# Hand-over from the routing phase to the expert phase: SP's waits on the row scatters

A Trainium2 kernel in raw Bass, reviewed for correctness before it was run.

## The reference

~~~python
import numpy as np
import jax
import jax.numpy as jnp
def _softmax(x, axis=-1):
    return jax.nn.softmax(x, axis=axis)
def _gelu(x):
    return jax.nn.gelu(x, approximate=True)
def _silu(x):
    return jax.nn.silu(x)
def _sigmoid(x):
    return jax.nn.sigmoid(x)
def _layernorm(x, axis=-1, eps=1e-05):
    m = jnp.mean(x, axis=axis, keepdims=True)
    v = jnp.var(x, axis=axis, keepdims=True)
    return (x - m) / jnp.sqrt(v + eps)
def _scatter_add(tgt, idx, src, axis=0):
    return tgt.at[idx].add(src)
def _segment_sum(src, seg, n):
    return jax.ops.segment_sum(src, seg, n)
kernel_name = 'mk_xattn_ffn_d1_seqx_r4_8e1ab7'
def setup_inputs(seed: int=0):
    np.random.seed(seed)
    _w = jnp.asarray
    def _rec_inputs():
        import jax
        import jax.numpy as jnp
        _rk = jax.random.key(seed)
        x = 4.136e-05 + 0.9999 * jax.random.normal(jax.random.fold_in(_rk, 1), (64, 256, 256), jnp.float32)
        _lenS = 256 - jax.random.randint(jax.random.fold_in(_rk, 7), (64,), 0, max(1, 256 // 4) + 1, jnp.int32)
        _lenS2 = 120 - jax.random.randint(jax.random.fold_in(_rk, 8), (64,), 0, max(1, 120 // 4) + 1, jnp.int32)
        _ctx_1024P = jax.random.normal(jax.random.fold_in(_rk, 11), (64, 16, 256), jnp.float32)
        _ctx_1024c = jax.random.dirichlet(jax.random.fold_in(_rk, 511), 0.3 * jnp.ones((16,), jnp.float32), (64, 120))
        _ctx_1024t = jnp.einsum('bsk,bkd->bsd', _ctx_1024c, _ctx_1024P)
        _ctx_1024t = _ctx_1024t * jax.lax.rsqrt(jnp.mean(jnp.square(_ctx_1024t)) + 1e-12) * 0.953939
        ctx_1024 = 7.22013e-05 + 1.00017 * (_ctx_1024t + 0.3 * jax.random.normal(jax.random.fold_in(_rk, 611), (64, 120, 256), jnp.float32))
        return (x, ctx_1024)
    x, ctx_1024 = _rec_inputs()
    def _L0_xattn_setup():
        import jax, jax.numpy as jnp
        import numpy as np
        D_MODEL = 256
        N_HEADS = 16
        D_HEAD = D_MODEL // N_HEADS
        LN_EPS = 1e-05
        def layer_norm(x, gamma, beta):
            mu = jnp.mean(x, axis=-1, keepdims=True)
            var = jnp.mean(jnp.square(x - mu), axis=-1, keepdims=True)
            return (x - mu) * jax.lax.rsqrt(var + LN_EPS) * gamma + beta
        key = jax.random.key(seed)
        ks = jax.random.split(key, 8)
        B, T = (4, 512)
        s = 1.0 / np.sqrt(D_MODEL)
        return {'encoder_seq': jax.random.normal(ks[0], (B, T, D_MODEL), jnp.float32), 'decoder_seq': jax.random.normal(ks[1], (B, T, D_MODEL), jnp.float32), 'Wq': jax.random.normal(ks[2], (D_MODEL, D_MODEL), jnp.float32) * s, 'bq': jnp.zeros((D_MODEL,), jnp.float32), 'Wk': jax.random.normal(ks[3], (D_MODEL, D_MODEL), jnp.float32) * s, 'bk': jnp.zeros((D_MODEL,), jnp.float32), 'Wv': jax.random.normal(ks[4], (D_MODEL, D_MODEL), jnp.float32) * s, 'bv': jnp.zeros((D_MODEL,), jnp.float32), 'ln_gamma': jnp.ones((D_MODEL,), jnp.float32), 'ln_beta': jnp.zeros((D_MODEL,), jnp.float32)}
    _L0_xattn_all = _L0_xattn_setup()
    _L0_xattn_in = {k: v for k, v in _L0_xattn_all.items() if k in ('Wq', 'bq', 'Wk', 'bk', 'Wv', 'bv', 'ln_gamma', 'ln_beta')}
    del _L0_xattn_all
    def _L0_ffn_setup():
        import jax, jax.numpy as jnp
        import numpy as np
        B, S, H, E = (2, 512, 256, 16)
        key = jax.random.key(seed)
        k0, k1, k2, k3 = jax.random.split(key, 4)
        tokens = jax.random.normal(k0, (B, S, H), dtype=jnp.float32)
        gate_w = jax.random.normal(k1, (E, H), dtype=jnp.float32) * H ** (-0.5)
        expert_w = jax.random.normal(k2, (E, H, H), dtype=jnp.float32) * H ** (-0.5)
        expert_b = jax.random.normal(k3, (E, H), dtype=jnp.float32) * 0.01
        return {'tokens': tokens, 'gate_w': gate_w, 'expert_w': expert_w, 'expert_b': expert_b}
    _L0_ffn_all = _L0_ffn_setup()
    _L0_ffn_in = {k: v for k, v in _L0_ffn_all.items() if k in ('gate_w', 'expert_w', 'expert_b')}
    del _L0_ffn_all
    return {'x': x, 'ctx_1024': ctx_1024, 'L0_xattn_Wq': _L0_xattn_in['Wq'], 'L0_xattn_bq': _L0_xattn_in['bq'], 'L0_xattn_Wk': _L0_xattn_in['Wk'], 'L0_xattn_bk': _L0_xattn_in['bk'], 'L0_xattn_Wv': _L0_xattn_in['Wv'], 'L0_xattn_bv': _L0_xattn_in['bv'], 'L0_xattn_ln_gamma': _L0_xattn_in['ln_gamma'], 'L0_xattn_ln_beta': _L0_xattn_in['ln_beta'], 'L0_ffn_gate_w': _L0_ffn_in['gate_w'], 'L0_ffn_expert_w': _L0_ffn_in['expert_w'], 'L0_ffn_expert_b': _L0_ffn_in['expert_b']}
def reference(x, ctx_1024, L0_xattn_Wq, L0_xattn_bq, L0_xattn_Wk, L0_xattn_bk, L0_xattn_Wv, L0_xattn_bv, L0_xattn_ln_gamma, L0_xattn_ln_beta, L0_ffn_gate_w, L0_ffn_expert_w, L0_ffn_expert_b):
    import jax
    import jax.numpy as jnp
    def _L0_xattn_ref(encoder_seq, decoder_seq, Wq, bq, Wk, bk, Wv, bv, ln_gamma, ln_beta):
        import jax, jax.numpy as jnp
        import numpy as np
        D_MODEL = 256
        N_HEADS = 16
        D_HEAD = D_MODEL // N_HEADS
        LN_EPS = 1e-05
        def layer_norm(x, gamma, beta):
            mu = jnp.mean(x, axis=-1, keepdims=True)
            var = jnp.mean(jnp.square(x - mu), axis=-1, keepdims=True)
            return (x - mu) * jax.lax.rsqrt(var + LN_EPS) * gamma + beta
        B, T_dec, _ = decoder_seq.shape
        T_enc = encoder_seq.shape[1]
        q = (decoder_seq @ Wq.T + bq).reshape(B, T_dec, N_HEADS, D_HEAD)
        k = (encoder_seq @ Wk.T + bk).reshape(B, T_enc, N_HEADS, D_HEAD)
        v = (encoder_seq @ Wv.T + bv).reshape(B, T_enc, N_HEADS, D_HEAD)
        scale = 1.0 / np.sqrt(D_HEAD)
        kv = jnp.einsum('bthd,bthe->bhde', k, v)
        att = jnp.einsum('bqhd,bhde->bqhe', q, kv) * scale
        att = att.reshape(B, T_dec, D_MODEL)
        return layer_norm(att + decoder_seq, ln_gamma, ln_beta)
    def _L0_ffn_ref(tokens, gate_w, expert_w, expert_b):
        import jax, jax.numpy as jnp
        import numpy as np
        B, S, H, E = (2, 512, 256, 16)
        b, s, h = tokens.shape
        logits = jnp.einsum('bsh,eh->bse', tokens, gate_w)
        weights = jax.nn.softmax(logits, axis=-1)
        top2_w, top2_idx = jax.lax.top_k(weights, 2)
        flat = tokens.reshape(b * s, h)
        flat_w = top2_w.reshape(b * s, 2)
        flat_idx = top2_idx.reshape(b * s, 2)
        y = jax.nn.relu(jnp.einsum('nh,edh->ned', flat, expert_w) + expert_b[None, :, :])
        sel = jnp.take_along_axis(y, flat_idx[:, :, None], axis=1)
        out = jnp.sum(sel * flat_w[:, :, None], axis=1)
        return out.reshape(b, s, h)
    x = x + _L0_xattn_ref(ctx_1024, _layernorm(x, axis=-1), L0_xattn_Wq, L0_xattn_bq, L0_xattn_Wk, L0_xattn_bk, L0_xattn_Wv, L0_xattn_bv, L0_xattn_ln_gamma, L0_xattn_ln_beta)
    x = x + _L0_ffn_ref(_layernorm(x, axis=-1), L0_ffn_gate_w, L0_ffn_expert_w, L0_ffn_expert_b)
    return x
_drawn_inputs = setup_inputs
def setup_inputs(seed=0):
    import zlib
    import numpy as np
    out = dict(_drawn_inputs(seed))
    spreads = {'L0_xattn_bq': (0.0, 0.1),
     'L0_xattn_bk': (0.0, 0.1),
     'L0_xattn_bv': (0.0, 0.1),
     'L0_xattn_ln_gamma': (1.0, 0.2),
     'L0_xattn_ln_beta': (0.0, 0.1)}
    factors = {'L0_ffn_expert_b': 38.448}
    for name, (base, spread) in spreads.items():
        noise = np.random.default_rng([zlib.crc32(name.encode()), seed]).standard_normal(out[name].shape)
        drawn = base * np.exp(spread * noise) if base else spread * noise
        out[name] = jnp.asarray(drawn.astype(out[name].dtype))
    for name, factor in factors.items():
        out[name] = (out[name] * factor).astype(out[name].dtype)
    return out
~~~

## The kernel before

This version deadlocked:

~~~text
DeadlockException: Deadlock detected!
simulate(): machine quiescent with 41 timeline(s) still parked — deadlock:
  core 0 I-1635: parked on SemWait { wait: SyncWait { sync_type: semaphore, id: 198, ant_name: Some("pad_rows_written1"), wait_mode: sem_ge_imm, wait_value: Some(256), wait_reg: None }, receive_overhead_ns: 8 }
  core 0 I-3229: parked on DeviceAcquire { device: Engine { engine: PE, component: WAIT_STAGE }, role: OTHER, parts: DeviceParts { mask: 65535, mode: 0 } }
  core 0 I-3229: parked on SemWait { wait: SyncWait { sync_type: semaphore, id: 203, ant_name: Some("row_pair_loaded0"), wait_mode: sem_ge_imm, wait_value: Some(32), wait_reg: None }, receive_overhead_ns: 29 }
  core 0 I-3230: parked on DeviceAcquire { device: Engine { engine: PE, component: WAIT_STAGE }, role: OTHER, parts: DeviceParts { mask: 65535, mode: 0 } }
  core 0 I-3231: parked on DeviceAcquire { device: Engine { engine: PE, component: WAIT_STAGE }, role: OTHER, parts: DeviceParts { mask: 65535, mode: 0 } }
  core 0 I-3232: parked on DeviceAcquire { device: Engine { engine: PE, component: WAIT_STAGE }, role: OTHER, parts: DeviceParts { mask: 65535, mode: 0 } }
  core 0 I-3234: parked on DeviceAcquire { device: Engine { engine: PE, component: WAIT_STAGE }, role: OTHER, parts: DeviceParts { mask: 65535, mode: 0 } }
  core 0 I-3235: parked on DeviceAcquire { device: Engine { engine: PE, component: WAIT_STAGE }, role: OTHER, parts: DeviceParts { mask: 65535, mode: 0 } }
[cut]
~~~

Parts that the change does not touch are left out, as marked.

~~~python
from contextlib import ExitStack
import concourse.bass as bass
from concourse import mybir
F32 = mybir.dt.float32
F32R = mybir.dt.float32r
BF16 = mybir.dt.bfloat16
I32 = mybir.dt.int32
U32 = mybir.dt.uint32
ALU = mybir.AluOpType
ACT = mybir.ActivationFunctionType
AX_X = mybir.AxisListType.X
P = 128
NB, S, D = 64, 256, 256
SC = 120
NH = 16
E = 16
NT = S // P
KC = D // P
TOK = NB * S
SCALE = (D // NH) ** -0.5
EPS = 1e-5
W0_COL, W1_COL, S_COL, ID_COL, POS_COL, RANK_COL, E0_COL, E1_COL = range(D, D + 8)
ROW = D + 8
FULL = D + ROW
PAD = P
REGION = TOK + 2 * PAD
TILES = TOK // P + E
SPARE = E // 2 * REGION
ROWS = SPARE + E * P
PAD_ID = TOK
OUT_ROWS = TOK + P
DUMP = TILES * P + P
U = 8
LEAD, LOOPS = 12, (NB - 4 - 12) // U
V = 16
PAIRS = V // 2
TRIPS = TILES // V
WE_PIECES = 8
RB = 4
LOG_EXP_SET = 6
class Batch:
# ... lines 42 to 47 left out
    def exists(self, low=0):
        return self.i is not None or low <= self.c < NB
    def times(self, k, plus=0):
        n = k * self.c + plus
# ... lines 52 to 86 left out
def build(nc, x, ctx_t, wkv_t, wq_t, gate_t, we_t, bkv, be, bq, gamma, beta, out):
    bins = [nc.dram_tensor("bins0", [ROWS, ROW], F32, kind="Internal").ap(),
            nc.dram_tensor("bins1", [DUMP + P, FULL], F32, kind="Internal").ap()]
    bkv_dram = nc.dram_tensor("bkv_dram", [3, 2 * D], BF16, kind="Internal").ap()
    be_dram = nc.dram_tensor("be_dram", [3, E * D], BF16, kind="Internal").ap()
    def parts_as_rows(dram):
        return dram.rearrange("n (p m) -> p n m", p=P)
    with ExitStack() as ctx:
        def sb(name, shape, dt=F32):
            return ctx.enter_context(nc.sbuf_tensor(name, shape, dt))
        def ps(name, shape, dt=F32):
            return ctx.enter_context(nc.psum_tensor(name, shape, dt))
        def sem(name):
            return ctx.enter_context(nc.semaphore(name))
# ... lines 101 to 153 left out
        top = sb("top", [P, NT, 8])
        top_i = sb("top_i", [P, NT, 8], U32)
        gaps = sb("gaps", [P, NT, E + 1])
        exps = sb("exps", [P, NT, E + 1])
        sums = sb("sums", [P, NT])
        inverse = sb("inverse", [P, NT])
        onehot = sb("onehot", [P, 2, NT, 2, E], BF16)
        picked = sb("picked", [P, NT * 2, E])
        ends = sb("ends", [P, 2, E])
        counts = sb("counts", [P, 2, E])
        pad_at = sb("pad_at", [P, 2, E], I32)
        cnt_i = sb("cnt_i", [P, 2, E], I32)
        tiles_i = sb("tiles_i", [P, 2, E], I32)
        tiles_f = sb("tiles_f", [P, 2, E])
        scan = sb("scan", [P, 2, 2, E])
        shift = sb("shift", [P, 2, E + 1])
        delta = sb("delta", [P, 2, E])
        reached = sb("reached", [P, 2, 2, E])
        reached_d = sb("reached_d", [P, 2, 2, E])
        found = sb("found", [P, 2, 2, 2])
        table = sb("table", [8, P], I32)
        base1 = sb("base1", [P, E])
        marks = sb("marks", [P, 2, 8, E])
        base_of = sb("base_of", [P, 8])
        row_in = sb("row_in", [P, V, FULL])
        row_flat = row_in[:].rearrange("p v r -> p (v r)")
        wkv = row_flat[:, 0:4 * D].rearrange("p (c n) -> p c n", c=KC)
        be_rows = row_flat[:, 4 * D:4 * D + E * D // 2].bitcast(BF16)
        put_at = sb("put_at", [P, V], I32)
        row_head = sb("row_head", [P, RB, 2, KC, P], F32R)
        row_rest = sb("row_rest", [P, RB, 2, KC, P], F32R)
        y = xh[:].rearrange("p a t d -> p (a t) d")[:, 0:V]
        ps_ht = ps("ps_ht", [P, KC, NT, P])
        ps_kv = ps("ps_kv", [P, 2 * D])
        ps_q = [ps(f"ps_q{n}", [P, 512]) for n in range(KC)]
        ps_mg = ps("ps_mg", [P, 512])
        ps_att = ps("ps_att", [P, NT, D])
        ps_h2t = ps("ps_h2t", [P, KC, NT, P])
        ps_rank = ps("ps_rank", [P, 512])
        ktv = ps_mg[:, 0:D]
        logits = ps_mg[:, D:D + NT * E].rearrange("p (t e) -> p t e", e=E)
        rank = ps_rank[:, 0:NT * 2 * E].rearrange("p (t c e) -> p t c e", t=NT, e=E)
        ps_rt = [ps_ht, ps_h2t] + [b[:].rearrange("p (t c n) -> p t c n", t=2, c=KC) for b in (ps_mg, ps_rank)]
        ps_y = [ps_att] + [b[:].rearrange("p (t d) -> p t d", t=2) for b in (ps_q[1], ps_kv, ps_q[0])]
        YB = len(ps_y)
        ps_fold = ps_ht[:].rearrange("p c t n -> p (c t n)")
        s_w = [sem(f"weights{n}_loaded") for n in range(4)]
        s_we = [sem(f"expert_weights_loaded{n}") for n in range(WE_PIECES)]
        s_whead = sem("weight_heads_ready")
        s_wrest = sem("weight_rests_ready")
        s_wsum = sem("weight_column_sums_ready")
        s_fold = sem("weights_with_bias_ready")
        s_gsum = sem("gate_column_sums_ready")
        s_gfold = sem("gate_weights_centred")
        s_be_in = sem("expert_bias_loaded")
        s_const = sem("pool_constants_made")
        s_step = sem("pool_step_done")
        s_passed = [sem(f"passed_by_{n}") for n in ("dve", "pool")]
        s_zero = sem("zeros_made")
        s_split = sem("bias_split_step")
        s_kvb = sem("kv_bias_rows_placed")
        s_eb = sem("expert_bias_rows_placed")
        s_kvd = sem("kv_bias_parts_in_dram")
        s_ebd = sem("expert_bias_parts_in_dram")
        s_init = sem("dram_fill_written")
        s_rank0 = sem("rank_started")
        s_x = [sem(f"x_loaded{n}") for n in range(4)]
        s_c = [sem(f"context_loaded{n}") for n in range(4)]
        s_wkvh = sem("kv_weight_heads_ready")
        s_wkvr = sem("kv_weight_rests_ready")
        s_chead = sem("context_head_ready")
        s_crest = sem("context_rest_ready")
        s_row = [sem(f"rows_scattered{n}") for n in range(4)]
        s_st = [sem(f"stats{n}_ready") for n in range(3)]
        s_mv = [sem(f"moments{n}_ready") for n in range(3)]
        s_ln = [sem(f"log_var{n}_ready") for n in range(3)]
        s_rstd = [sem(f"rstd{n}_ready") for n in range(3)]
        s_nmr = {0: sem("shift0_ready"), 2: sem("shift2_ready")}
        s_h = sem("h_ready")
        s_pht = sem("h_transposed")
        s_ht = sem("h_t_copied")
        s_pkv = sem("kv_projected")
        s_kv = sem("kv_copied")
        s_pq = sem("q_projected")
        s_q = sem("q_copied")
        s_pm = sem("ktv_multiplied")
        s_m = sem("ktv_masked")
        s_patt = sem("attention_multiplied")
        s_att = sem("attention_residual_ready")
        s_scaled = sem("scaled_ready")
        s_xb = sem("x_beta_ready")
        s_x1 = sem("x1_tile_ready")
        s_h2 = sem("h2_ready")
        s_ph2t = sem("h2_transposed")
        s_h2t = sem("h2_t_copied")
        s_pg = sem("logits_ready")
        s_sc = sem("scores_copied")
        s_top = sem("top_values_ready")
        s_topi = sem("top_indices_ready")
        s_gap = sem("gap_ready")
        s_topf = sem("indices_as_floats")
        s_sums = sem("exp_sums_ready")
        s_inv = sem("exp_sums_inverted")
        s_oh = sem("onehot_ready")
        s_exp = sem("exps_ready")
        s_w0 = sem("first_weight_ready")
        s_w1 = sem("second_weight_ready")
        s_id = sem("ids_advanced")
        s_prk = sem("ranks_ready")
        s_pick = sem("rank_picked")
        s_pos = sem("positions_ready")
        s_end = sem("rank_ends_ready")
        s_pad = [sem(f"pad_positions{k}_ready") for k in range(2)]
        s_padw = [sem(f"pad_rows_written{k}") for k in range(2)]
        s_tab = sem("table_step")
        s_found = sem("table_columns_ready")
        s_tt = sem("table_transposed")
        s_table = sem("table_placed")
        s_in = [sem(f"row_pair_loaded{n}") for n in range(PAIRS)]
        s_prt = sem("row_pair_transposed")
        s_rhead = sem("row_heads_ready")
        s_rt = sem("row_pair_copied")
        s_py = sem("pair_multiplied")
        s_y = sem("pair_result_ready")
        s_loc = sem("second_position_step")
        s_sum2 = sem("pair_rows_summed")
        s_put = [sem(f"pair_rows_put{n}") for n in range(PAIRS)]
        x_v = x.rearrange("(n p t) d -> n p t d", p=P, t=NT)
        def batch_of(view, b):
            if b.i is None:
                return view[b.c]
            return view[bass.ds(b.times(1), 1)].rearrange("o p a d -> (o p) a d")
        def pieces(step, each):
            return range(min(step * each, WE_PIECES), min((step + 1) * each, WE_PIECES))
        def piece(n):
            return slice(n * E * D // WE_PIECES, (n + 1) * E * D // WE_PIECES)
        pad_rows = [pad[:, D:FULL], pad[:]]
        def fill(eng, k, low, high):
            eng.wait_ge(s_pad[k], 1)
            eng.wait_ge(s_const, 2)
            regs = [eng.alloc_register(f"pad{k}_{e}") for e in range(low, high)]
            eng.load(regs, pad_at[0:1, k, low:high])
            for e, reg in zip(range(low, high), regs):
                at = nc.snap(reg, min_val=0, max_val=(SPARE - P, TILES * P)[k])
                eng.dma_start(bins[k][bass.ds(at, P), :], pad_rows[k]).then_inc(s_padw[k], 16)
            for reg in regs:
                eng.free_register(reg)
        block = ctx.enter_context(nc.Block())
        @block.sync
        def _(sp):
            def load(b):
                n = b.buf(4)
                if b.i is not None or b.c >= 4:
                    sp.wait_ge(s_xb, (b - 4).times(1, 1))
                    sp.wait_ge(s_h, (b - 4).times(1, 1))
                    sp.wait_ge(s_crest, (b - 4).times(1, 1))
                sp.dma_start(x_sb[:, n], batch_of(x_v, b)).then_inc(s_x[n], 16)
                sp.dma_start(c_sb[:, n], batch_of(ctx_t, b)).then_inc(s_c[n], 16)
            load(Batch(None, 0))
            sp.dma_start(bkv_in[:], bkv.rearrange("(p n) -> p n", p=P)).then_inc(s_w[1], 16)
            sp.dma_start(be_in[:], be.rearrange("(p n) -> p n", p=P)).then_inc(s_be_in, 16)
            sp.dma_start(wkv, wkv_t.rearrange("(c p) n -> p c n", p=P)).then_inc(s_w[0], 16)
            sp.dma_start(wq[:], wq_t.rearrange("(c p) n -> p c n", p=P)).then_inc(s_w[2], 16)
            sp.dma_start(bq_sb[:], bq).then_inc(s_w[2], 16)
            sp.dma_start(beta_sb[:], beta.partition_broadcast(P)).then_inc(s_w[3], 16)
            sp.dma_start(gamma_sb[:], gamma.partition_broadcast(P)).then_inc(s_w[3], 16)
            sp.dma_start(wg[:], gate_t.rearrange("(c p) n -> p c n", p=P)).then_inc(s_w[3], 16)
            load(Batch(None, 1))
            sp.wait_ge(s_split, 5)
            sp.dma_start(parts_as_rows(bkv_dram), bkv_part[:]).then_inc(s_kvd, 16)
            load(Batch(None, 2))
            sp.wait_ge(s_kvd, 16)
            sp.wait_ge(s_zero, 2)
            sp.dma_start(bkv_rows[0:65:32, :], bkv_dram).then_inc(s_kvb, 16)
            sp.wait_ge(s_split, 10)
            sp.dma_start(parts_as_rows(be_dram), be_part[:]).then_inc(s_ebd, 16)
            load(Batch(None, 3))
            sp.wait_ge(s_zero, 3)
            sp.wait_ge(s_ebd, 16)
            sp.dma_start(be_rows[0:65:32, :], be_dram).then_inc(s_eb, 16)
            def prepare_experts(step):
                for n in pieces(step, 4):
                    sp.dma_start(we[:, :, piece(n)],
                                 we_t.rearrange("(c p) n -> p c n", p=P)[:, :, piece(n)]
                                 ).then_inc(s_we[n], 16)
                if step >= LEAD - 8:
                    sp.wait_ge(s_const, 2)
                    q, k = divmod(step - (LEAD - 8), 2)
                    first = (SPARE, TOK)[k] + 4 * q * P
                    sp.dma_start(bins[k][first:first + 4 * P, :].rearrange("(j p) d -> p j d", p=P),
                                 pad_rows[k].unsqueeze(1).to_broadcast([P, 4, (ROW, FULL)[k]])).then_inc(s_init, 16)
            def step(s):
                nxt = s + 4
                if nxt.exists():
                    load(nxt)
                if s.i is None and s.c < LEAD:
                    prepare_experts(s.c)
            dense_steps(sp, step, 0, NB)
            fill(sp, 0, 0, E // 2)
            for n in range(4):
                sp.wait_ge(s_row[n], 64 * (NB // 4))
            sp.wait_ge(s_table, 1)
            first_rows = table_reader(nc, sp, table, 0, ROWS - P)
            def load_first(k, i):
                firsts = first_rows(k, i)
                first_trip = isinstance(i, int) and i == 0
                if first_trip:
                    sp.wait_ge(s_padw[k], E * 16)
                for j in range(PAIRS):
                    if not first_trip:
                        sp.wait_ge(s_put[j], slot_uses(k, i, j, 32))
                    for t in range(2):
                        sp.dma_start(row_in[:, 2 * j + t, D:FULL],
                                     bins[k][bass.ds(firsts[2 * j + t], P), :]).then_inc(s_in[j], 16)
                if first_trip:
                    sp.wait_ge(s_init, 16 * 8)
                    fill(sp, 1, 0, E)
            def load_second(k, i):
                if isinstance(i, int) and i == 0:
                    for j in range(PAIRS):
                        sp.wait_ge(s_put[j], 32 * TRIPS)
                for j in range(PAIRS):
                    if not (isinstance(i, int) and i == 0):
                        sp.wait_ge(s_sum2, pair_number(k, i, j) - PAIRS + 1)
                    for t in range(2 * j, 2 * j + 2):
                        sp.dma_start(row_in[:, t, :],
                                     bins[k][bass.ds(i * (V * P) + t * P, P), :]).then_inc(s_in[j], 16)
            expert_bodies(sp, load_first, 0, peel_first=1, peel_last=1)
            expert_bodies(sp, load_second, 1, peel_first=1)
            for j in range(PAIRS):
                sp.wait_ge(s_put[j], 2 * 32 * TRIPS)
        @block.gpsimd
        def _(pool):
            steps = [0]
            def done(ins):
                steps[0] += 1
                ins.then_inc(s_step, 1)
                pool.wait_ge(s_step, steps[0])
            done(pool.memset(ident[:], 0.0))
            done(pool.affine_select(out=ident[:], in_=ident[:], compare_op=ALU.not_equal, fill=1.0, base=0,
                                    pattern=[[-1, P]], channel_multiplier=1))
            done(pool.memset(ones_bf[:], 1.0))
            done(pool.memset(ones_row[:], 1.0))
            done(pool.memset(minus_ones[:], -1.0))
            done(pool.affine_select(out=before[:], in_=ones_bf[:], compare_op=ALU.is_gt, fill=0.0, base=0,
                                    pattern=[[1, P]], channel_multiplier=-1))
            done(pool.affine_select(out=not_before[:], in_=ones_bf[:], compare_op=ALU.is_ge, fill=0.0, base=0,
                                    pattern=[[-1, P]], channel_multiplier=1))
            G = D // NH
            mask = head_mask[:].rearrange("p c (g j) -> p c g j", j=G)
            done(pool.memset(head_mask[:], SCALE))
            done(pool.affine_select(out=mask, in_=mask, compare_op=ALU.is_ge, fill=0.0, base=0,
                                    pattern=[[0, KC], [-G, P // G], [0, G]], channel_multiplier=1))
            done(pool.affine_select(out=mask, in_=mask, compare_op=ALU.is_ge, fill=0.0, base=G - 1,
                                    pattern=[[0, KC], [G, P // G], [0, G]], channel_multiplier=-1))
            done(pool.iota(iota_e[:], [[1, E]], base=0, channel_multiplier=0,
                           allow_small_or_imprecise_dtypes=True))
            done(pool.iota(tile_no[:], [[P, 2]], base=0, channel_multiplier=1,
                           allow_small_or_imprecise_dtypes=True))
            done(pool.memset(bin_base[:], 0.0))
            base = bin_base[:].rearrange("p t c (r o) -> p t c r o", o=2)
            for t in range(NT):
                done(pool.iota(base[:, t, 0, :, 0], [[REGION, E // 2]], base=0, channel_multiplier=0,
                               allow_small_or_imprecise_dtypes=True))
                done(pool.iota(base[:, t, 0, :, 1], [[-REGION, E // 2]], base=1 - REGION, channel_multiplier=0,
                               allow_small_or_imprecise_dtypes=True))
            done(pool.iota(id_step[:], [[0, NT]], base=4 * S, channel_multiplier=0))
            done(pool.memset(rows[:, :, :, D:ROW], 0.0))
            ids = rows[:].bitcast(I32)[:, :, :, ID_COL]
            pool.iota(ids, [[S, 4], [1, NT]], base=0, channel_multiplier=NT).then_inc(s_const, 1)
            pool.wait_ge(s_w[3], 48)
            def make_pads():
                pool.wait_ge(s_const, 1)
                done(pool.memset(pad[:], 0.0))
                marks_of_pad = pad[:, D:FULL]
                done(pool.memset(marks_of_pad[:, E1_COL:E1_COL + 1], -1.0))
                done(pool.iota(marks_of_pad[:, RANK_COL:RANK_COL + 1].bitcast(I32), [[1, 1]], base=DUMP,
                               channel_multiplier=1))
                pool.iota(marks_of_pad[:, ID_COL:ID_COL + 1].bitcast(I32), [[1, 1]], base=PAD_ID,
                          channel_multiplier=1).then_inc(s_const, 1)
            def context_rest(b):
                pool.wait_ge(s_chead, b.times(1, 1))
                if b.i is not None or b.c >= 2:
                    pool.wait_ge(s_pkv, (b - 2).times(1, 1))
                pool.tensor_tensor(c_rest[:, b.buf(2)], c_sb[:, b.buf(4)],
                                   c_head[:, b.buf(2)].bitcast(F32),
                                   ALU.subtract).then_inc(s_crest, 1)
            context_rest(Batch(None, 0))
            def step(s):
                p = s - 1
                if p.exists():
                    pool.wait_ge(s_x1, p.times(NT, NT))
                if (s + 1).exists():
                    context_rest(s + 1)
                if s.exists():
                    n = s.buf(2)
                    pool.wait_ge(s_x[s.buf(4)], s.uses(4, 16))
                    pool.tensor_tensor(x_beta[:, n], x_sb[:, s.buf(4)],
                                       beta_sb[:].unsqueeze(1).to_broadcast([P, NT, D]),
                                       ALU.add).then_inc(s_xb, 1)
                if s.i is None and s.c == 0:
                    make_pads()
                if s.i is None and s.c >= 4:
                    for n in pieces(s.c - 4, 1):
                        pool.wait_ge(s_whead, n + 1)
                        pool.tensor_tensor(we_rest[:, :, piece(n)], we[:, :, piece(n)],
                                           we_head[:, :, piece(n)].bitcast(F32),
                                           ALU.subtract).then_inc(s_wrest, 1)
                f = s - 3
                if f.exists():
                    r = rows[:, f.buf(4)]
                    pool.wait_ge(s_w0, f.times(1, 1))
                    pool.tensor_tensor(r[:, :, W1_COL], r[:, :, W0_COL], exps[:, :, E], ALU.mult).then_inc(s_w1, 1)
                    if f.i is not None or f.c >= 4:
                        pool.wait_ge(s_row[f.buf(4)], (f - 4).uses(4, 32))
                        ids = r[:, :, ID_COL].bitcast(I32)
                        pool.tensor_tensor(ids, ids, id_step[:], ALU.add).then_inc(s_id, 1)
                        pool.wait_ge(s_id, (f - 4).times(1, 1))
                    pool.wait_ge(s_w1, f.times(1, 1))
                    pool.wait_ge(s_pos, f.times(1, 1))
                    settle(pool, s_passed[1])
                    for t in range(NT):
                        pool.indirect_dma_start(
                            out=bins[0], in_=r[:, t, :],
                            out_offset=bass.IndirectOffsetOnAxis(
                                ap=r[:, t, POS_COL:POS_COL + 1].bitcast(I32), axis=0),
                            in_offset=None).then_inc(s_row[f.buf(4)], 16)
            dense_steps(pool, step, 0, NB + 3)
            pool.wait_ge(s_init, 16 * 8)
            pool.wait_ge(s_padw[1], 16 * E)
            def put(k, i):
                for j in range(PAIRS):
                    pool.wait_ge(s_sum2, pair_number(k, i, j) + 1)
                    settle(pool, s_passed[1])
                    for t in range(2 * j, 2 * j + 2):
                        pool.indirect_dma_start(
                            out=bins[1] if k == 0 else out, in_=row_in[:, t, :] if k == 0 else y[:, t, :],
                            out_offset=bass.IndirectOffsetOnAxis(ap=put_at[:, t:t + 1], axis=0),
                            in_offset=None).then_inc(s_put[j], 16)
            expert_bodies(pool, put, 0)
            expert_bodies(pool, put, 1)
        @block.tensor
        def _(pe):
            pe.wait_ge(s_const, 1)
            pe.matmul(ps_rank[:, 0:NT * 2 * E], ones_row[:], bin_base[0:1].rearrange("o t c e -> o (t c e)"),
                      start=True, stop=False, skip_group_check=True).then_inc(s_rank0, 1)
            def project_kv(s):
                pe.wait_ge(s_crest, s.times(1, 1))
                if s.i is not None or s.c >= 1:
                    pe.wait_ge(s_kv, (s - 1).times(1, 1))
                elif s.c == 0:
                    pe.wait_ge(s_wkvr, 1)
                    pe.wait_ge(s_kvb, 16)
                for c in range(KC):
                    head, rest = c_head[:, s.buf(2), c, :], c_rest[:, s.buf(2), c, :]
                    pe.matmul(ps_kv[0:SC, :], head, wkv_head[:, c, :], start=(c == 0), stop=False)
                    pe.matmul(ps_kv[0:SC, :], head, wkv_rest[:, c, :], start=False, stop=False)
                    pe.matmul(ps_kv[0:SC, :], rest, wkv_head[:, c, :], start=False, stop=False)
                pe.matmul(ps_kv[0:SC, :], ones_bf[:, 0:SC], bkv_rows[:], start=False, stop=True).then_inc(s_pkv, 1)
            def attend(b):
                pe.wait_ge(s_q, b.times(2, 2))
                pe.wait_ge(s_m, b.times(1, 1))
                if b.i is not None or b.c >= 1:
                    pe.wait_ge(s_att, (b - 1).times(1, 1))
                for t in range(NT):
                    for c in range(KC):
                        mm = pe.matmul(ps_att[:, t, c * P:(c + 1) * P], q_t[:, c, t, :], kvm[:, c, :],
                                       start=True, stop=True)
                mm.then_inc(s_patt, 1)
            def transpose_h(b):
                pe.wait_ge(s_h, b.times(1, 1))
                if b.i is not None or b.c >= 1:
                    pe.wait_ge(s_ht, (b - 1).times(1, 1))
                if b.i is None and b.c >= 2:
                    pe.wait_ge(s_gfold, 1)
                if b.i is None and b.c >= 3:
                    pe.wait_ge(s_fold, min(b.c - 2, WE_PIECES))
                for c in range(KC):
                    for t in range(NT):
                        mm = pe.transpose(ps_ht[:, c, t, :], h[:, b.buf(4), t, c * P:(c + 1) * P], ident[:])
                mm.then_inc(s_pht, 1)
            def multiply_ktv(b):
                pe.wait_ge(s_kv, b.times(1, 1))
                if b.i is not None or b.c >= 3:
                    pe.wait_ge(s_sc, (b - 3).times(1, 1))
                for c in range(KC):
                    mm = pe.matmul(ktv[:, c * P:(c + 1) * P], kv[:, 0, c * P:(c + 1) * P],
                                   kv[:, 1, c * P:(c + 1) * P], start=True, stop=True)
                mm.then_inc(s_pm, 1)
            def project_q(b, dc):
                if dc == 0:
                    if b.i is None and b.c == 0:
                        pe.wait_ge(s_w[2], 32)
                    pe.wait_ge(s_ht, b.times(1, 1))
                if b.i is not None or b.c >= 1:
                    pe.wait_ge(s_q, (b - 1).times(2, dc + 1))
                for c in range(KC):
                    mm = pe.matmul(ps_q[dc][:, 0:S], wq[:, c, dc * P:(dc + 1) * P], h_t[:, c, :, :],
                                   start=(c == 0), stop=(c == KC - 1))
                mm.then_inc(s_pq, 1)
            def transpose_h2(b):
# ... lines 555 to 561 left out
            def gate(b):
                pe.wait_ge(s_h2t, b.times(1, 1))
                pe.wait_ge(s_m, (b + 2).times(1, 1) if (b + 2).exists() else NB)
                if b.i is None and b.c >= NB - 2:
                    pe.wait_ge(s_sc, b.c)
                elif b.i is None and b.c == 0:
# ... lines 568 to 603 left out
            def step(s):
# ... lines 605 to 622 left out
                if (s - 2).exists():
                    gate(s - 2)
            dense_steps(pe, step, 0, NB + 3)
            close_ranks(Batch(None, NB - 1)).then_inc(s_end, 1)
            pe.wait_ge(s_found, 1)
            pe.transpose(ps_kv[0:8, 0:P], found[:].rearrange("p q c h -> p (q c h)"), ident[:]).then_inc(s_tt, 1)
# ... lines 629 to 661 left out
        def _(act):
# ... lines 663 to 693 left out
            def shift_of_x1(b):
                act.wait_ge(s_rstd[2], b.times(1, 1))
                if b.i is not None or b.c >= 4:
                    act.wait_ge(s_row[b.buf(4)], (b - 4).uses(4, 32))
                for t in range(NT):
                    a = act.activation(rows[:, b.buf(4), t, S_COL:S_COL + 1], mv[:, 2, b.buf(2), t, 0:1], ACT.Identity,
# ... lines 700 to 731 left out
            def step(s):
# ... lines 733 to 757 left out
                for n in pieces(s.c - 3, 1) if s.i is None and s.c >= 3 else ():
                    act.wait_ge(s_fold, n + 1)
                    act.activation(we_head[:, :, piece(n)], we[:, :, piece(n)], ACT.Copy).then_inc(s_whead, 1)
            dense_steps(act, step, -1, NB + 3)
            fill(act, 0, E // 2, E)
            def head_rows(k, i, j):
# ... lines 764 to 790 left out
        def _(dve):
# ... lines 792 to 834 left out
            def indices_as_floats(b):
                dve.wait_ge(s_topi, b.times(1, 1))
                if b.i is not None or b.c >= 4:
                    dve.wait_ge(s_row[b.buf(4)], (b - 4).uses(4, 32))
                dve.tensor_copy(rows[:, b.buf(4), :, E0_COL:E1_COL + 1], top_i[:, :, 0:2]).then_inc(s_topf, 1)
            def mark_experts(b):
# ... lines 841 to 977 left out
            split(be_in[:], be_rest, be_part, 5)
            dense_steps(dve, step, -1, NB + 3)
            steps = [0]
            def done(*ins):
# ... lines 982 to 1075 left out
def kernel(**inputs):
# ... lines 1077 to 1081 left out
    arrays = {
        "x": c(g["x"].reshape(TOK, D)),
        "ctx_t": c(g["ctx_1024"].transpose(0, 2, 1).reshape(NB, KC, P, SC).transpose(0, 2, 1, 3)),
        "wkv_t": c(np.concatenate([g["Wk"].T, g["Wv"].T], axis=1)),
        "wq_t": c(g["Wq"].T),
# ... lines 1087 to 1095 left out
    args = [nc.dram_tensor(f"in_{n}", a.shape, mybir.dt.from_np(a.dtype), kind="ExternalInput").ap()
            for n, a in arrays.items()]
    out = nc.dram_tensor("out_rows", (OUT_ROWS, D), F32, kind="ExternalOutput").ap()
    build(nc, *args, out)
    r = run_bass_kernel_spmd(nc, [{f"in_{n}": a for n, a in arrays.items()}], core_ids=[0])
    return r.results[0]["out_rows"][0:TOK].reshape(NB, S, D)
~~~

## The change

Before SP reads binned rows back from DRAM for the expert matmuls, every row scatter of the dense phase must have landed in `bins[0]`. The change sets the total that SP awaits on each of the four `rows_scattered` semaphores to the number of increments that GpSimd's scatters make over all batches. SP can then go on to load row tiles, write the second set of pad rows and feed the expert loops.

~~~diff
--- before.py
+++ after.py
@@ -350,9 +350,9 @@
                     prepare_experts(s.c)
             dense_steps(sp, step, 0, NB)
             fill(sp, 0, 0, E // 2)
             for n in range(4):
-                sp.wait_ge(s_row[n], 64 * (NB // 4))
+                sp.wait_ge(s_row[n], 32 * (NB // 4))
             sp.wait_ge(s_table, 1)
             first_rows = table_reader(nc, sp, table, 0, ROWS - P)
             def load_first(k, i):
                 firsts = first_rows(k, i)
~~~

## The check

The check is the build for the chip, then a run in the instruction-level simulator with its race detector on. The run must end, and the outputs must be finite and agree with the reference within bounds. The ways it can end:

A. it passes
B. a data race: two accesses to the same memory (SBUF, PSUM or DRAM) that nothing orders, a PSUM bank conflict among them
C. a semaphore race: a wait that different increments can meet, or an increment or clear that is not ordered with a wait and can change what the wait sees
D. deadlock or hang: instructions wait on each other for ever, whether the build finds the cycle, the simulator stops, or the run times out
E. NaN or inf turns up in an output or on the way
F. wrong values: finite, but they differ from the reference by more than the check allows
G. a read of memory that was never written or still holds another tile's data, or an access out of bounds
H. the build refuses the kernel: no space, an operand or instruction that the hardware rules do not allow, or a check of the builder such as low-precision accumulation
I. the chip stops the program with an error

## The review, before the run

**The changed wait.** `s_row[n]` is incremented only by the scatter in the GpSimd step. It runs `for t in range(NT)`, one `indirect_dma_start` each, with `.then_inc(s_row[f.buf(4)], 16)`. NT is 2, so one batch adds 32. The 64 batches use four slots, so each semaphore ends at 16 × 32 = 512.
- The old wait asked for 64 × 16 = 1024, which can never arrive.
- The new wait asks for 32 × 16 = 512, the exact final total. It cannot pass with a scatter still in flight, and no other increment can satisfy it.
- The reuse waits agree: `(f - 4).uses(4, 32)` on GpSimd, and the same form on ScalarE and VectorE.

**Does this explain the whole deadlock?** GpSimd was parked on `pad_rows_written1 >= 256`, which only `fill(sp, 1, 0, E)` raises. That call sits in `load_first`, behind the changed wait. PE was parked on `row_pair_loaded0 >= 32`, also fed by `load_first`. Both follow from SP being stuck. PE had passed `s_found`, so the dense loop and much of the table work had already run.

**The chain after the wait.**
- `s_table`: set after PE's transpose of `found`. It does not depend on SP's later work in any line shown.
- `s_padw[0]`: eight fills from SP and eight from ScalarE, 16 × 16 = 256, awaited as `E * 16`. Both fills come before any wait on expert data.
- `s_init`: steps 4 to 11 give 8 DMAs, 128 in all, awaited as `16 * 8`.
- `s_padw[1]`: 16 fills, 256. SP issues the first trip's loads, then the fills, and never waits on a put before them. No cycle.
- `s_in[j]`: two loads per pair, 32, matching PE's parked wait.
- `s_put[j]`: two scatters per pair and trip, 32 × 9 = 288 per phase. SP waits `32 * TRIPS`, then `2 * 32 * TRIPS`. Both match.

**DRAM ordering.** The loads of `bins[0]` follow the full `s_row` totals and `s_padw[0]`. Trip 0 reads before SP waits on `s_init`, but at least 128 tiles are real, so tiles 0 to 15 do not point into the spare rows. In `bins[1]`, `s_init` precedes the overlapping pad fills. GpSimd waits for `s_padw[1]` before its first put, and `load_second` waits for all phase-0 puts.

**SBUF reuse.** `row_in` shares bytes with `wkv` and `be_rows`. Their readers belong to early dense work, and the scatters SP awaits come after the last batches. A phase-0 slot is reloaded only after `s_put[j]`. A phase-1 slot is reloaded after `s_sum2`, because the put then reads `y`.

**Bounds.** The highest pad start in `bins[1]` is `TILES * P`, ending at `DUMP`. Dump rows run to `DUMP + P`, the tensor's end. `PAD_ID + p` stays within `OUT_ROWS`. The largest row number, about 135,000, is exact in fp32.

**Least trust.** The expert phase past the first load did not run in the previous version, and its PE, ScalarE and VectorE bodies are largely not shown. In the lines shown, the doubtful place is the dump rows. Pad rows of different tiles scatter to the same `DUMP + p` rows, and later to the same `PAD_ID + p` rows. The Trainium skill's "DMA: Bandwidth & Descriptors" says that sharing a queue does not order two DMAs' writes. The values are never used: `bins[1]` is loaded only below `TILES * P`, and only `[0:TOK]` of the output is returned. Whether the detector objects to these same-queue writes is the open question. The dense scatters gave no report, but their rows are distinct, so they do not settle it.

**Numerics.** The change touches no arithmetic.

Chances: A 0.68, B 0.08, C 0.03, D 0.07, E 0.02, F 0.07, G 0.03, H 0.01, I 0.01.

Forecast: A

## The result

The version failed with a data race.

~~~text
RaceCondition: Single-core race (core 0)
WRITE(bins1) without proper synchronization with prior op WRITE(bins1) that updates pair_rows_put4 to 48, but this WRITE only waited on pair_rows_put4 >= 32. Both are SDMA packets (numbered per (queue, engine) ring, over the whole run, in the order their producers registered them): prior is packet #152 on SWDGE queue 0 (qPoolDynamic) engine 10; current is packet #153 on SWDGE queue 0 (qPoolDynamic) engine 0: different SDMA engines of one queue, and nothing but a waited semaphore orders packets across engines. Remedy: wait the earlier DMA's semaphore before issuing the later one, or keep every  [cut]
Prior Instruction I-1687 :  PL DMACopy out=[dt.float32@bins1_set:[[520, 18688], [1, 520]]] in=[dt.float32@row_in_set+4160:[[8320, 128], [1, 520]], dt.int32@put_at_set+8:[[16, 128], [1, 1]], R[Pool_last_index_1685]] queue=qPoolDynamic mode=Copy oob_is_err=True cce_op=AluOpType.bypass single_packet=False ant_dge_precooked=False  update:S[pair_rows_put4]+=16
Current Instruction I-1690 :  PL DMACopy out=[dt.float32@bins1_set:[[520, 18688], [1, 520]]] in=[dt.float32@row_in_set+4680:[[8320, 128], [1, 520]], dt.int32@put_at_set+9:[[16, 128], [1, 1]], R[Pool_last_index_1688]] queue=qPoolDynamic mode=Copy oob_is_err=True cce_op=AluOpType.bypass single_packet=False ant_dge_precooked=False  update:S[pair_rows_put4]+=16
~~~

## The repair

A later version passed the same check. Against the failing version:

~~~diff
--- before.py
+++ after.py
@@ -22,19 +22,19 @@
 W0_COL, W1_COL, S_COL, ID_COL, POS_COL, RANK_COL, E0_COL, E1_COL = range(D, D + 8)
 ROW = D + 8
 FULL = D + ROW
 PAD = P
 REGION = TOK + 2 * PAD
 TILES = TOK // P + E
 SPARE = E // 2 * REGION
 ROWS = SPARE + E * P
 PAD_ID = TOK
-OUT_ROWS = TOK + P
+OUT_ROWS = TOK + 2 * E * P
 DUMP = TILES * P + P
 U = 8
 LEAD, LOOPS = 12, (NB - 4 - 12) // U
 V = 16
 PAIRS = V // 2
 TRIPS = TILES // V
 WE_PIECES = 8
 RB = 4
 LOG_EXP_SET = 6
@@ -80,19 +80,19 @@
     regs = [eng.alloc_register(f"column{column}_{n}") for n in range(V)]
     def read(k, i):
         half = int(isinstance(i, int) and i * V >= P)
         row = (column * 2 + k) * 2 + half
         eng.load(regs, table[row:row + 1, bass.ds(i * V - half * P, V)])
         return [nc.snap(r, min_val=0, max_val=max_val) for r in regs]
     return read
 def build(nc, x, ctx_t, wkv_t, wq_t, gate_t, we_t, bkv, be, bq, gamma, beta, out):
     bins = [nc.dram_tensor("bins0", [ROWS, ROW], F32, kind="Internal").ap(),
-            nc.dram_tensor("bins1", [DUMP + P, FULL], F32, kind="Internal").ap()]
+            nc.dram_tensor("bins1", [DUMP + 2 * E * P, FULL], F32, kind="Internal").ap()]
     bkv_dram = nc.dram_tensor("bkv_dram", [3, 2 * D], BF16, kind="Internal").ap()
     be_dram = nc.dram_tensor("be_dram", [3, E * D], BF16, kind="Internal").ap()
     def parts_as_rows(dram):
         return dram.rearrange("n (p m) -> p n m", p=P)
     with ExitStack() as ctx:
         def sb(name, shape, dt=F32):
             return ctx.enter_context(nc.sbuf_tensor(name, shape, dt))
         def ps(name, shape, dt=F32):
             return ctx.enter_context(nc.psum_tensor(name, shape, dt))
@@ -122,19 +122,20 @@
         bkv_in = sb("bkv_in", [P, 2 * D // P])
         be_in = sb("be_in", [P, E * D // P])
         bkv_rest = sb("bkv_rest", [P, 2, 2 * D // P])
         be_rest = sb("be_rest", [P, 2, E * D // P])
         bkv_part = sb("bkv_part", [P, 3, 2 * D // P], BF16)
         be_part = sb("be_part", [P, 3, E * D // P], BF16)
         bq_sb = sb("bq_sb", [P, KC])
         gamma_sb = sb("gamma_sb", [P, D])
         beta_sb = sb("beta_sb", [P, D])
-        pad = sb("pad", [P, FULL])
+        zeros = sb("zeros", [P, 2 * D])
+        pad_facts = sb("pad_facts", [P, 2, E, ROW - D])
         xh = sb("xh", [P, 2, 4 * NT, D])
         x_sb, h = [xh[:, n].rearrange("p (b t) d -> p b t d", t=NT) for n in range(2)]
         c_sb = sb("c_sb", [P, 4, KC, SC])
         c_head = sb("c_head", [P, 2, KC, SC], F32R)
         c_rest = sb("c_rest", [P, 2, KC, SC], F32R)
         h_t = sb("h_t", [P, KC, NT, P])
         kv = sb("kv", [SC, 2, D])
         q_t = sb("q_t", [P, KC, NT, P])
         kvm = sb("kvm", [P, KC, P])
@@ -281,27 +282,28 @@
         x_v = x.rearrange("(n p t) d -> n p t d", p=P, t=NT)
         def batch_of(view, b):
             if b.i is None:
                 return view[b.c]
             return view[bass.ds(b.times(1), 1)].rearrange("o p a d -> (o p) a d")
         def pieces(step, each):
             return range(min(step * each, WE_PIECES), min((step + 1) * each, WE_PIECES))
         def piece(n):
             return slice(n * E * D // WE_PIECES, (n + 1) * E * D // WE_PIECES)
-        pad_rows = [pad[:, D:FULL], pad[:]]
+        facts_at = (D, 2 * D)
         def fill(eng, k, low, high):
             eng.wait_ge(s_pad[k], 1)
             eng.wait_ge(s_const, 2)
             regs = [eng.alloc_register(f"pad{k}_{e}") for e in range(low, high)]
             eng.load(regs, pad_at[0:1, k, low:high])
             for e, reg in zip(range(low, high), regs):
                 at = nc.snap(reg, min_val=0, max_val=(SPARE - P, TILES * P)[k])
-                eng.dma_start(bins[k][bass.ds(at, P), :], pad_rows[k]).then_inc(s_padw[k], 16)
+                eng.dma_start(bins[k][bass.ds(at, P), 0:facts_at[k]], zeros[:, 0:facts_at[k]]).then_inc(s_padw[k], 16)
+                eng.dma_start(bins[k][bass.ds(at, P), facts_at[k]:], pad_facts[:, 0, e, :]).then_inc(s_padw[k], 16)
             for reg in regs:
                 eng.free_register(reg)
         block = ctx.enter_context(nc.Block())
         @block.sync
         def _(sp):
             def load(b):
                 n = b.buf(4)
                 if b.i is not None or b.c >= 4:
                     sp.wait_ge(s_xb, (b - 4).times(1, 1))
@@ -334,45 +336,48 @@
             def prepare_experts(step):
                 for n in pieces(step, 4):
                     sp.dma_start(we[:, :, piece(n)],
                                  we_t.rearrange("(c p) n -> p c n", p=P)[:, :, piece(n)]
                                  ).then_inc(s_we[n], 16)
                 if step >= LEAD - 8:
                     sp.wait_ge(s_const, 2)
                     q, k = divmod(step - (LEAD - 8), 2)
                     first = (SPARE, TOK)[k] + 4 * q * P
-                    sp.dma_start(bins[k][first:first + 4 * P, :].rearrange("(j p) d -> p j d", p=P),
-                                 pad_rows[k].unsqueeze(1).to_broadcast([P, 4, (ROW, FULL)[k]])).then_inc(s_init, 16)
+                    spare = bins[k][first:first + 4 * P, :].rearrange("(j p) d -> p j d", p=P)
+                    sp.dma_start(spare[:, :, 0:facts_at[k]],
+                                 zeros[:, 0:facts_at[k]].unsqueeze(1).to_broadcast([P, 4, facts_at[k]])
+                                 ).then_inc(s_init, 16)
+                    sp.dma_start(spare[:, :, facts_at[k]:], pad_facts[:, 1, 4 * q:4 * q + 4, :]).then_inc(s_init, 16)
             def step(s):
                 nxt = s + 4
                 if nxt.exists():
                     load(nxt)
                 if s.i is None and s.c < LEAD:
                     prepare_experts(s.c)
             dense_steps(sp, step, 0, NB)
             fill(sp, 0, 0, E // 2)
             for n in range(4):
                 sp.wait_ge(s_row[n], 32 * (NB // 4))
             sp.wait_ge(s_table, 1)
             first_rows = table_reader(nc, sp, table, 0, ROWS - P)
             def load_first(k, i):
                 firsts = first_rows(k, i)
                 first_trip = isinstance(i, int) and i == 0
                 if first_trip:
-                    sp.wait_ge(s_padw[k], E * 16)
+                    sp.wait_ge(s_padw[k], 2 * E * 16)
                 for j in range(PAIRS):
                     if not first_trip:
                         sp.wait_ge(s_put[j], slot_uses(k, i, j, 32))
                     for t in range(2):
                         sp.dma_start(row_in[:, 2 * j + t, D:FULL],
                                      bins[k][bass.ds(firsts[2 * j + t], P), :]).then_inc(s_in[j], 16)
                 if first_trip:
-                    sp.wait_ge(s_init, 16 * 8)
+                    sp.wait_ge(s_init, 2 * 16 * 8)
                     fill(sp, 1, 0, E)
             def load_second(k, i):
                 if isinstance(i, int) and i == 0:
                     for j in range(PAIRS):
                         sp.wait_ge(s_put[j], 32 * TRIPS)
                 for j in range(PAIRS):
                     if not (isinstance(i, int) and i == 0):
                         sp.wait_ge(s_sum2, pair_number(k, i, j) - PAIRS + 1)
                     for t in range(2 * j, 2 * j + 2):
@@ -418,24 +423,24 @@
                 done(pool.iota(base[:, t, 0, :, 1], [[-REGION, E // 2]], base=1 - REGION, channel_multiplier=0,
                                allow_small_or_imprecise_dtypes=True))
             done(pool.iota(id_step[:], [[0, NT]], base=4 * S, channel_multiplier=0))
             done(pool.memset(rows[:, :, :, D:ROW], 0.0))
             ids = rows[:].bitcast(I32)[:, :, :, ID_COL]
             pool.iota(ids, [[S, 4], [1, NT]], base=0, channel_multiplier=NT).then_inc(s_const, 1)
             pool.wait_ge(s_w[3], 48)
             def make_pads():
                 pool.wait_ge(s_const, 1)
-                done(pool.memset(pad[:], 0.0))
-                marks_of_pad = pad[:, D:FULL]
-                done(pool.memset(marks_of_pad[:, E1_COL:E1_COL + 1], -1.0))
-                done(pool.iota(marks_of_pad[:, RANK_COL:RANK_COL + 1].bitcast(I32), [[1, 1]], base=DUMP,
-                               channel_multiplier=1))
-                pool.iota(marks_of_pad[:, ID_COL:ID_COL + 1].bitcast(I32), [[1, 1]], base=PAD_ID,
+                done(pool.memset(zeros[:], 0.0))
+                done(pool.memset(pad_facts[:], 0.0))
+                done(pool.memset(pad_facts[:, :, :, E1_COL - D], -1.0))
+                number = pad_facts[:].bitcast(I32)
+                done(pool.iota(number[:, :, :, RANK_COL - D], [[E * P, 2], [P, E]], base=DUMP, channel_multiplier=1))
+                pool.iota(number[:, :, :, ID_COL - D], [[E * P, 2], [P, E]], base=PAD_ID,
                           channel_multiplier=1).then_inc(s_const, 1)
             def context_rest(b):
                 pool.wait_ge(s_chead, b.times(1, 1))
                 if b.i is not None or b.c >= 2:
                     pool.wait_ge(s_pkv, (b - 2).times(1, 1))
                 pool.tensor_tensor(c_rest[:, b.buf(2)], c_sb[:, b.buf(4)],
                                    c_head[:, b.buf(2)].bitcast(F32),
                                    ALU.subtract).then_inc(s_crest, 1)
             context_rest(Batch(None, 0))
@@ -473,20 +478,20 @@
                     pool.wait_ge(s_pos, f.times(1, 1))
                     settle(pool, s_passed[1])
                     for t in range(NT):
                         pool.indirect_dma_start(
                             out=bins[0], in_=r[:, t, :],
                             out_offset=bass.IndirectOffsetOnAxis(
                                 ap=r[:, t, POS_COL:POS_COL + 1].bitcast(I32), axis=0),
                             in_offset=None).then_inc(s_row[f.buf(4)], 16)
             dense_steps(pool, step, 0, NB + 3)
-            pool.wait_ge(s_init, 16 * 8)
-            pool.wait_ge(s_padw[1], 16 * E)
+            pool.wait_ge(s_init, 2 * 16 * 8)
+            pool.wait_ge(s_padw[1], 2 * E * 16)
             def put(k, i):
                 for j in range(PAIRS):
                     pool.wait_ge(s_sum2, pair_number(k, i, j) + 1)
                     settle(pool, s_passed[1])
                     for t in range(2 * j, 2 * j + 2):
                         pool.indirect_dma_start(
                             out=bins[1] if k == 0 else out, in_=row_in[:, t, :] if k == 0 else y[:, t, :],
                             out_offset=bass.IndirectOffsetOnAxis(ap=put_at[:, t:t + 1], axis=0),
                             in_offset=None).then_inc(s_put[j], 16)
~~~

## Which parts matter

Each of these was run through the same check:

- only the part of the repair at lines 31 to 31 (from `OUT_ROWS = TOK + P`) of the failing version: failed with a data race, as before
- only the part of the repair at lines 361 to 369 (from `sp.wait_ge(s_padw[k], E * 16)`) of the failing version: deadlocked ("DeadlockException: Deadlock detected! / simulate(): machine quiescent with 41 timeline(s) still parked — deadlock: /   core 0 I-1635: parked on SemWait { wait: SyncWait { sync_type: semaphore, id: 198, ant_name: Some("pad_rows_written1"), wait_mode: sem_ge_imm, wait_value: Some(256), wait_reg: None }, receive_overhead_ns: 8 }")
- the repair without its part at lines 361 to 369 (from `sp.wait_ge(s_padw[k], E * 16)`) of the failing version: failed with a semaphore race ("SemaphoreRace: SP (I-8825) waits for semaphore $197 pad_rows_written0 >= 256, which can be met by Activation (I-6221) (incremented it to 16), SP (I-314) (incremented it to 32), Activation (I-6226) (incremented it to 48), SP (I-319) (incremented it to 64), Activation (I-6233) (incremented it to 80), SP (I-326) (incremented it to 96), Activation (I-6238) (incremented it to 112), SP (I-331) (incremented it to 128), Activation (I-6245) (incremented it to 144), SP (I-338) (incremented it to 160), Activation (I-6250) (incremented it to 176), SP (I-343) (increm")

## Why

**The fault.** Pad rows of different tiles are scattered to the same dump rows, and no wait orders the two scatters of a pair. The lines were there before the change. The earlier version stopped at SP's wait for 1024, so it never reached the expert phase's puts. The new count, `32 * (NB // 4)`, is right and stays in the repair.

**Where the shared rows come from.** `make_pads` fills one tile `pad` with `base=DUMP, channel_multiplier=1` in RANK_COL and `base=PAD_ID` in ID_COL. `fill` copies that tile to all 16 experts' pad places, and `prepare_experts` broadcasts it over the 16 spare tiles. Row p of every block therefore names `DUMP + p`. The code that turns this mark into `put_at` is left out. DUMP is 144 × 128 + 128 = 18560, and `DUMP + P` gives the 18688 rows in the tool's access pattern.

**Which two writes.** The inputs start at `row_in_set+4160` and `row_in_set+4680`. Divided by FULL = 520, these are t = 8 and t = 9, the two scatters of pair j = 4.
- Each trip adds 32 to `pair_rows_put4`, so the write that raises it to 48 is the first of the second trip.
- The packet numbers fit, if each scatter is one packet on each ring and the count starts at 0. 64 batches × 2 dense scatters is 128, the first trip adds 16, and t = 8 follows 8 others, which gives #152. The next is #153. They belong to tiles 24 and 25.

**What orders them.** Before the pair, GpSimd runs `pool.wait_ge(s_sum2, pair_number(k, i, j) + 1)` and `settle`, then issues both scatters. It knows 32 because SP reloads the slot only after `sp.wait_ge(s_put[j], slot_uses(k, i, j, 32))`, and the pair's later stages follow that load. Nothing makes it wait for 48. The packets are on engines 10 and 0, so the common queue does not order them either.

**Why rows decide.** The dense scatters are also unordered within a batch, with distinct rows, and drew no report. The repaired version still issues two scatters per pair with no wait between them, and passes.

**What cures it.** `pad_facts` numbers the marks with `[[E * P, 2], [P, E]]`. This gives 2 × 16 × 128 = 4096 distinct dump rows and as many distinct ids. `fill` takes block `0, e` and the spare fill takes `1, 4 * q:4 * q + 4`. `bins1` and `OUT_ROWS` grow to hold these rows. The overlap is gone, so this is a cure and not a silenced check.

**What follows from it.** Zeros and marks now travel as two DMAs, so the `s_padw` and `s_init` totals double.
- The doubled waits alone deadlock, because SP awaits 512 where 256 arrive.
- The repair without them is a semaphore race, because 256 is no longer a final total.
- The larger `OUT_ROWS` alone leaves the race. It serves the second phase's scatters to `out`, for which no run shows a report.

**Not settled.** No run isolates `pad_facts` with the larger `bins1`. Which dump row collided, and which experts' rows tiles 24 and 25 hold, is not shown. Nor is it shown why no earlier pair of scatters was reported. Ordering the scatters by waits on `s_put` instead was not run.

## On a chip

By the code shown, only the checker objects: phase 2 loads `bins1` below row `TILES * P`, and only `[0:TOK]` of `out` is returned, so the contested rows are never used. The Trainium skill's "DMA: Bandwidth & Descriptors" says nothing orders DMAs across the 16 engines, so which write lands last would be undefined there. No chip run is shown.

## The review in hindsight

The review found the cause and forecast another letter. It named as least trusted that "Pad rows of different tiles scatter to the same `DUMP + p` rows", and gave B 0.08. The arithmetic on the changed wait and on the later counts held.

The step that went wrong is "Whether the detector objects to these same-queue writes is the open question." The review had just cited the page saying that a shared queue does not order two DMAs' writes. It then added "The values are never used", which has no bearing on a report. Case B asks for two accesses to the same memory that nothing orders, and use of the value does not enter into it.

The printed code could have narrowed the question. `put` waits on `s_sum2`, runs `settle`, then issues two scatters, and no line of it that is shown waits on `s_put`. One `pad` tile feeds every block, so two tiles in flight that both hold pads can name the same row. The point that the dense scatters' rows are distinct was sound, and it left shared dump rows as an untested and unordered case.

## What to carry to other kernels

When a change frees a deadlock, the code behind the wait may run for the first time, so check it as if it were new. Rows that only absorb padding still count as memory: check that no two writes in flight, in one scatter or in several, name the same dump row, or that the later scatter waits for the earlier one's full semaphore count. Issuing from one queue orders nothing across DMA engines. When a repair splits one DMA into two, recount every wait on its semaphore: here a total set too high deadlocked and one left too low was a semaphore race.
